# A change to a kernel

A Trainium2 kernel in raw Bass. Each change is traced through the code before it is run; then its result is given, and at the end why.

## The inputs

From the reference program:

~~~python
kernel_name = 'mk_gnn_ffn_d1_gnn_r8_6d8924'
_drawn_inputs = setup_inputs
def setup_inputs(seed: int=0):
    np.random.seed(seed)
    _w = jnp.asarray
    def _rec_inputs():
        import jax
        import jax.numpy as jnp
        _gk = jax.random.key(seed)
        x = -0.0003713 + 1 * jax.random.normal(jax.random.fold_in(_gk, 1), (6250, 256), jnp.float32)
        src = jax.random.randint(jax.random.fold_in(_gk, 2), (200000,), 0, 6250, jnp.int32)
        dst = jax.random.randint(jax.random.fold_in(_gk, 3), (200000,), 0, 6250, jnp.int32)
        _o = jnp.argsort(dst, stable=True)
        src = src[_o]
        dst = dst[_o]
        edge_type_8 = jax.random.randint(jax.random.fold_in(_gk, 12), (200000,), 0, 8, jnp.int32)
        return (x, src, dst, edge_type_8)
    x, src, dst, edge_type_8 = _rec_inputs()
    def _L0_gnn_setup():
        import jax, jax.numpy as jnp
        import numpy as np
        N, E, D, R, L = (6250, 31250, 256, 8, 3)
        key = jax.random.key(seed)
        k = jax.random.split(key, 7)
        scale = 1.0 / np.sqrt(D)
        x = jax.random.normal(k[0], (N, D), dtype=jnp.float32)
        edge_index = jax.random.randint(k[1], (2, E), 0, N, dtype=jnp.int64)
        edge_type = jax.random.randint(k[2], (E,), 0, R, dtype=jnp.int64)
        W_rel = jax.random.normal(k[3], (L, R, D, D), dtype=jnp.float32) * scale
        W_root = jax.random.normal(k[4], (L, D, D), dtype=jnp.float32) * scale
        bias = jax.random.normal(k[5], (L, D), dtype=jnp.float32) * 0.02
        return {'x': x, 'edge_index': edge_index, 'edge_type': edge_type, 'W_rel': W_rel, 'W_root': W_root, 'bias': bias}
    _L0_gnn_all = _L0_gnn_setup()
    _L0_gnn_in = {k: v for k, v in _L0_gnn_all.items() if k in ('W_rel', 'W_root', 'bias')}
    del _L0_gnn_all
    def _L0_ffn_setup():
        import jax, jax.numpy as jnp
        import numpy as np
        EPS = 1e-08
        key = jax.random.key(seed)
        kx, kw, kb = jax.random.split(key, 3)
        B, S, K, N = (64, 512, 256, 256)
        x = jax.random.normal(kx, (B, S, K), dtype=jnp.float32)
        bound_w = np.sqrt(6.0 / K) / np.sqrt(1.0 + 5.0)
        weight = jax.random.uniform(kw, (N, K), dtype=jnp.float32, minval=-bound_w, maxval=bound_w)
        bound_b = 1.0 / np.sqrt(K)
        bias = jax.random.uniform(kb, (N,), dtype=jnp.float32, minval=-bound_b, maxval=bound_b)
        return {'x': x, 'weight': weight, 'bias': bias}
    _L0_ffn_all = _L0_ffn_setup()
    _L0_ffn_in = {k: v for k, v in _L0_ffn_all.items() if k in ('weight', 'bias')}
    del _L0_ffn_all
    return {'x': x, 'src': src, 'dst': dst, 'edge_type_8': edge_type_8, 'L0_gnn_W_rel': _L0_gnn_in['W_rel'], 'L0_gnn_W_root': _L0_gnn_in['W_root'], 'L0_gnn_bias': _L0_gnn_in['bias'], 'L0_ffn_weight': _L0_ffn_in['weight'], 'L0_ffn_bias': _L0_ffn_in['bias']}
def setup_inputs(seed=0):
    import zlib
    import numpy as np
    out = dict(_drawn_inputs(seed))
    spreads = {}
    factors = {'L0_gnn_bias': 8.0, 'L0_ffn_bias': 200.0}
    for name, (base, spread) in spreads.items():
        noise = np.random.default_rng([zlib.crc32(name.encode()), seed]).standard_normal(out[name].shape)
        drawn = base * np.exp(spread * noise) if base else spread * noise
        out[name] = jnp.asarray(drawn.astype(out[name].dtype))
    for name, factor in factors.items():
        out[name] = (out[name] * factor).astype(out[name].dtype)
    return out
~~~

## The kernel

This version passes the check below. Parts that the changes do not touch are left out, as marked.

~~~python
from contextlib import ExitStack
import concourse.bass as bass
from concourse import mybir
N, D, E, R, L = 6250, 256, 200000, 8, 3
P = 128
KH = D // P
TILES = -(-N // P)
LAST_ROWS = N - (TILES - 1) * P
NP_ = TILES * P
CH = 3
TE = CH * P
TPG = 9
GROUPS = -(-E // (TE * TPG))
TRIPLES = GROUPS * TPG
CHUNKS = TRIPLES * CH
WIN = 16
SLOTS = P + WIN
BLOCKS = -(-TRIPLES // P)
FULL_BLOCKS = TRIPLES // P
LAST_TRIPLES = TRIPLES - FULL_BLOCKS * P
# ... lines 21 to 24 left out
AHEAD = TPG
# ... lines 26 to 29 left out
FETCHED = GROUPS - 1
# ... lines 31 to 42 left out
LOG_EPS = 1e-8
assert TRIPLES == FULL_TRIPLES + 2 and 0 < TAIL < TE and BLOCKS == FULL_BLOCKS + 1 and TILES == sum(X_TILES)
assert WIN * R == P and GROUPS > TILES and GROUPS % 2 == 0 and (TILES - 1) % SP_UNROLL == 0 and (FETCHED - 1) % SP_UNROLL == 0 and ROW_BYTES == 1 << ROW_SHIFT and 2 * LOADS < SP_ROWS < 3 * LOADS
def gnn_ffn(nc, x, src, dst, etype, w_rel, w_root, gnn_bias, ffn_w, ffn_b, out):
# ... lines 47 to 50 left out
    AX = mybir.AxisListType.X
# ... lines 52 to 57 left out
    with ctx:
        def sb(name, shape, dt):
            return ctx.enter_context(nc.sbuf_tensor(name, shape, dt))
        def at(name, shape, dt, base, offset=0):
            return nc.alloc_sbuf_tensor_at(name, shape, dt, offset=base + offset)
        def sem(name):
            return ctx.enter_context(nc.semaphore(name))
        rows = sb("rows", [P, TPG * CH * D], fp32)
# ... lines 66 to 70 left out
        edge_bytes = BLOCKS * TE * 4
        edges_at = nc.sbuf_base + (-nc.sbuf_base) % 32
        dst_raw = sb("dst_raw", [P, BLOCKS, TE], i32)
        code_f = sb("code_f", [P, BLOCKS, TE], fp32)
        far_at = at("far_at", [QUARTERS, FETCHED * LOADS], i32, edges_at)
        assert FETCHED * LOADS * 4 <= 2 * edge_bytes
        src_raw = at("src_raw", [P, BLOCKS, TE], i32, wrel_at)
        type_raw = at("type_raw", [P, BLOCKS, TE], i32, wrel_at, edge_bytes)
        assert 2 * edge_bytes <= KH * R * D * 4
        src_f = src_raw[:, :, :].bitcast(fp32)
        key_f = dst_raw[:, :, :].bitcast(fp32)
# ... lines 82 to 84 left out
        agg = sb("agg", [P, 2 * KH, R, SLOTS], fp32)
        onehot = sb("onehot", [P, BATCHES, BATCH * CH, P], fp32)
        onehot_x = sb("onehot_x", [P, CH, P], fp32)
        idx = sb("idx", [P, TRIPLES, CH], u32)
        key = sb("key", [P, TRIPLES + AHEAD, CH], fp32)
        code = sb("code", [P, TRIPLES, CH], fp32)
        code_x = sb("code_x", [P, CH], fp32)
        far_rows = sb("far_rows", [P, 2 * D], fp32)
        rows_x = sb("rows_x", [P, CH * D], fp32)
        sums_x = sb("sums_x", [P, KH, P], fp32)
        in_first = sb("in_first", [P, GROUPS], fp32)
        in_second = sb("in_second", [P, GROUPS], fp32)
        place_bc = sb("place_bc", [P, 3, GROUPS], fp32)
# ... lines 98 to 101 left out
        meta_row = sb("meta_row", [1, GROUPS * META], i32)
# ... lines 103 to 107 left out
        one_row = sb("one_row", [1, P], fp32)
        eps_col = sb("eps_col", [P, 1], fp32)
        zero_col = sb("zero_col", [P, 1], fp32)
        ident = sb("ident", [P, P], fp32)
        ident_bf = sb("ident_bf", [P, P], bf16)
# ... lines 113 to 115 left out
        wT = sb("wT", [P, KH, D], fp32)
        wsT = sb("wsT", [P, KH, D], bf16)
        wmax_bc = sb("wmax_bc", [P, D], fp32)
        wmax = sb("wmax", [P, 4], fp32)
        mmax = sb("mmax", [P, 2], fp32)
        x1 = sb("x1", [P, D], fp32)
        mag = sb("mag", [P, D], fp32)
# ... lines 123 to 129 left out
        span = sb("span", [P, 2, BLOCKS], fp32)
        tmin, tmax = span[:, 0, :], span[:, 1, :]
        spare = onehot[0:1, :, :, :].rearrange("p b c n -> p (b c n)")
        span_row = spare[:, 0:2 * TRIPLES]
        span9 = span_row.rearrange("p (m g k) -> p m g k", m=2, k=TPG)
        g_range = spare[:, 2 * TRIPLES:3 * TRIPLES].rearrange("p (g k) -> p g k", k=TPG)
        figures = spare[:, 3 * TRIPLES:3 * TRIPLES + 11 * GROUPS].rearrange("p (f g) -> p f g", g=GROUPS)
        g_f, g_place, g_int = figures[:, 0:6, :], figures[:, 6:9, :], figures[:, 9:11, :].bitcast(i32)
        assert 3 * TRIPLES + 11 * GROUPS <= BATCHES * BATCH * CH * P and FULL_BLOCKS * P == 512
        g_meta = meta_row[:, :].rearrange("p (g m) -> p g m", m=META)
        by_tile = sb("by_tile", [TILES, GROUPS], fp32)
        tile_f = sb("tile_f", [TILES, 3], fp32)
        w_raw = sb("w_raw", [P, KH, D], fp32)
        w_sgn = sb("w_sgn", [P, KH, D], bf16)
        diag = sb("diag", [P, KH, P], fp32)
        ones = sb("ones", [P, P], fp32)
        banks = [ctx.enter_context(nc.psum_tensor(f"bank{i}", [P, 512], fp32)) for i in range(8)]
        seg = [banks[i][:, 0:D].rearrange("p (h n) -> p h n", h=KH) for i in range(3)]
        out_ps = banks[3][:, 0:D]
# ... lines 149 to 154 stand in the diff
        nextT_ps = banks[7][:, 0:D].rearrange("p (h n) -> p h n", h=KH)
        next_ps = banks[7][:, D:2 * D]
        mag_ps = banks[7][:, 0:D].rearrange("p (h n) -> p h n", h=KH)
        sgn_ps = banks[7][:, D:D + P].bitcast(bf16).rearrange("p (h n) -> p h n", h=KH)
        x_loaded = [sem(f"x_loaded{c}") for c in range(XCHUNKS)]
        src_padded = sem("src_padded")
        edges_padded = sem("edges_padded")
        x_padded = sem("x_padded")
        src_loaded = sem("src_loaded")
        dst_loaded = sem("dst_loaded")
# ... lines 165 to 167 left out
        ident_ready = sem("ident_ready")
# ... lines 169 to 171 left out
        key_ready = sem("key_ready")
        turned = sem("turned")
# ... lines 174 to 181 left out
        meta_ready = sem("meta_ready")
        place_turned = sem("place_turned")
        place_loaded = sem("place_loaded")
# ... lines 185 to 198 left out
        ffn_loaded = sem("ffn_loaded")
        w_ready = sem("w_ready")
        w_transposed = sem("w_transposed")
        w_taken = sem("w_taken")
# ... lines 203 to 212 left out
        agg_zeroed = sem("agg_zeroed")
        x_tile_loaded = sem("x_tile_loaded")
        xT_ps_ready = sem("xT_ps_ready")
        xT_ready = sem("xT_ready")
# ... lines 217 to 223 left out
        group_done = sem("group_done")
# ... lines 225 to 250 left out
        FULL_EDGES = FULL_BLOCKS * P * TE
        REST = FULL_TRIPLES - FULL_BLOCKS * P
# ... lines 253 to 263 left out
        def _(sp):
# ... lines 265 to 268 left out
            for c, (lo, hi) in enumerate(x_chunks):
# ... lines 270 to 274 left out
            def load_edges(to, of, landed):
                sp.dma_start(to[:, 0:FULL_BLOCKS, :], of[0:FULL_EDGES].rearrange("(b p e) -> p b e", p=P, e=TE)).then_inc(landed, 16)
                sp.dma_start(to[0:REST, FULL_BLOCKS, :], of[FULL_EDGES:FULL_TRIPLES * TE].rearrange("(p e) -> p e", e=TE)).then_inc(landed, 16)
                sp.dma_start(to[REST:REST + 1, FULL_BLOCKS, 0:TAIL], of[FULL_TRIPLES * TE:E].unsqueeze(0)).then_inc(landed, 16)
            load_edges(dst_raw, dst, dst_loaded)
            sp.dma_start(dst_raw[REST:REST + 1, FULL_BLOCKS, TAIL:TE], dst[E - (TE - TAIL):E].unsqueeze(0)).then_inc(dst_loaded, 16)
            sp.dma_start(dst_raw[REST + 1:REST + 2, FULL_BLOCKS, :], dst[E - TE:E].unsqueeze(0)).then_inc(dst_loaded, 16)
            for c, (lo, hi) in enumerate(x_chunks):
                sp.wait_ge(xn_ready, hi)
                sp.dma_start(tables[0][lo * P:hi * P, :].rearrange("(t p) d -> p t d", p=P), x_in[:, lo:hi, :]).then_inc(first_stored, 16)
            load_edges(type_raw, etype, types_loaded)
            sp.dma_start(w_raw[:, :, :], ffn_w.rearrange("(h p) k -> p h k", p=P)).then_inc(ffn_loaded, 16)
            sp.dma_start(bias_bc[:, :, :], gnn_bias.unsqueeze(0).to_broadcast([P, L, D])).then_inc(biases_loaded, 16)
            sp.dma_start(fbias_bc[:, :], ffn_b.unsqueeze(0).to_broadcast([P, D])).then_inc(biases_loaded, 16)
            sp.wait_ge(turned, 11)
# ... lines 290 to 300 left out
            def multiplied(layer, g):
                if not isinstance(g, int):
                    sp.wait_ge(agg_added, g * TPG + (layer * TRIPLES + 3 - TPG))
# ... lines 304 to 324 left out
            load_tile(GROUPS - 1, TILES - 1)
            for layer in range(1, L):
                sp.wait_ge(out_ready, layer * GROUPS + 1)
# ... lines 328 to 347 left out
        def _(pool):
# ... lines 349 to 353 left out
            def iota_to(to, of, pattern, base, by_partition):
                step(pool.iota(of, pattern=pattern, base=base, channel_multiplier=by_partition))
                step(pool.tensor_copy(to, of))
            pool.memset(src_raw[:, FULL_BLOCKS, :], 0).then_inc(src_padded, 1)
            pool.memset(dst_raw[:, FULL_BLOCKS, :], 0).then_inc(edges_padded, 1)
            pool.memset(type_raw[:, FULL_BLOCKS, :], NO_TYPE).then_inc(edges_padded, 1)
            step(pool.memset(ident[:, :], 1.0))
            step(pool.affine_select(ident[:, :], ident[:, :], pattern=[[1, P]], compare_op=ALU.is_equal,
                                    fill=0.0, base=0, channel_multiplier=-1))
            pool.tensor_copy(ident_bf[:, :], ident[:, :]).then_inc(ident_ready, 1)
            pool.wait_ge(src_loaded, 16 * 5)
            pool.tensor_copy(src_f, src_raw[:, :, :]).then_inc(src_ready, 1)
            iota_to(tile_code[:, :], iota_i[:, :], [[P * R, TILES], [1, R]], 0, 0)
            iota_to(node_code[:, :], iota_i[:, 0:P], [[R, P]], 0, 0)
            iota_to(own_place[:, :], iota_i[:, 0:1], [[0, 1]], 0, 1)
            iota_to(tile_f[:, 0:1], iota_i[0:TILES, 0:1], [[0, 1]], P, P)
            iota_to(tile_f[:, 1:2], iota_i[0:TILES, 0:1], [[0, 1]], 1, 1)
            iota_to(g_f[:, 0, :], iota_i[0:1, 0:GROUPS], [[1, GROUPS]], 0, 0)
# ... lines 372 to 377 stand in the diff
                    pool.wait_ge(first_stored, 16 * XCHUNKS)
                else:
                    pool.wait_ge(stored, 16 * TILES * layer + 16)
                for g in range(GROUPS):
                    for k in range(TPG if g < GROUPS - 1 else TPG - 1):
                        n = layer * TRIPLES + g * TPG + k
                        if n >= TPG:
                            pool.wait_ge(seg_ready, n - TPG + 1)
                        for j in range(CH - 1 if k == TPG - 1 and (layer < L - 1 or g % 2) else CH):
                            s = (k * CH + j) * D
# ... lines 388 to 392 left out
        def _(pe):
# ... lines 394 to 399 left out
            def products(to, of, hot, k=0, hot_k=0, far=None):
                for h in range(KH):
                    for j in range(CH):
                        s = (k * CH + j) * D + h * P
                        row = of[:, s:s + P]
                        if far is not None and j == CH - 1:
                            row = far_rows[:, far * D + h * P:far * D + (h + 1) * P]
                        last = nc.tensor.matmul(to[:, h, :], row, hot[:, hot_k * CH + j, :], start=(j == 0), stop=(j == CH - 1))
                return last
            def far_landed(layer, g, b):
                if layer < L - 1:
                    pe.wait_ge(gathered[TPG - 1], g * (16 * (CH - 1)) + (layer * FETCHED + 1) * (16 * (CH - 1)))
# ... lines 412 to 415 left out
                pe.wait_ge(gathered[TPG - 1], g * (16 * CH - 8) + (layer * FETCHED * 16 * (CH - 1) + 16 * CH - 8 * b))
# ... lines 417 to 419 left out
            def rows_of(layer, g, k, b=None):
                if k < TPG - 1:
                    pe.wait_ge(gathered[k], (g + layer * GROUPS) * (16 * CH) + 16 * CH)
                else:
                    far_landed(layer, g, b)
            def extra_products(layer, g, more):
                with pe.If(more > 0):
                    transform(layer, g + layer * GROUPS)
# ... lines 428 to 454 left out
            def turn(gg):
# ... lines 456 to 458 left out
                for h in range(KH):
                    last = nc.tensor.transpose(xT_ps[:, h, :], x_tile[:, h * P:(h + 1) * P], ident[:, :])
                last.then_inc(xT_ps_ready, 1)
            def transform(layer, count):
                with pe.If(pe.snap(owed, min_val=0, max_val=1) > 0):
                    pe.wait_ge(rel_loaded, 32 * (layer + 1))
                    pe.wait_ge(agg_ready, count + 1)
                    pe.wait_ge(group_done, count + 1)
                    pe.sem_inc(pe_mark, 1)
                    def multiply(half):
                        for r in range(R):
                            for h in range(KH):
                                last = nc.tensor.matmul(out_ps, agg[:, half * KH + h, r, 0:P], wrel[:, h, r * D:(r + 1) * D],
# ... lines 472 to 481 left out
            def group(layer, g, late=None):
                gg = g + layer * GROUPS
# ... lines 484 to 487 left out
                for k in range(TPG):
                    n = g * TPG + (layer * TRIPLES + k)
# ... lines 490 to 523 left out
                    if layer == 0 and k == TPG - 3:
                        pe.wait_ge(root_loaded, 16 * L)
                        pe.wait_ge(xT_ready, gg + 1)
# ... lines 527 to 530 left out
            pe.wait_ge(ident_ready, 1)
            def turn_edges(of, first_bank):
                for j in range(CH):
                    for b in range(FULL_BLOCKS):
                        last = nc.tensor.transpose(banks[first_bank + j][:, b * P:(b + 1) * P], of[:, b, j * P:(j + 1) * P], ident[:, :])
                    last.then_inc(turned, 1)
            def turn_last(of, bank, first):
                for j in range(CH):
                    c = first + j * LAST_TRIPLES
                    last = nc.tensor.transpose(banks[bank][:, c:c + LAST_TRIPLES], of[0:LAST_TRIPLES, FULL_BLOCKS, j * P:(j + 1) * P],
                                               ident[0:LAST_TRIPLES, 0:LAST_TRIPLES])
                return last
            pe.wait_ge(src_ready, 1)
            turn_edges(src_f, 0)
            turn_last(src_f, 3, 0).then_inc(turned, 1)
            pe.wait_ge(idx_ready, 1)
            pe.wait_ge(span_ready, 1)
            for m in range(2):
                for b in range(FULL_BLOCKS):
                    nc.tensor.matmul(banks[3 + 4 * m][0:1, b * P:(b + 1) * P], span[:, m, b:b + 1], ident[:, :], start=True, stop=True)
                last = nc.tensor.matmul(banks[6][0:1, m * LAST_TRIPLES:(m + 1) * LAST_TRIPLES], span[:, m, FULL_BLOCKS:BLOCKS],
                                        ident[:, 0:LAST_TRIPLES], start=True, stop=True)
            last.then_inc(span_turned, 1)
# ... lines 554 to 581 stand in the diff
                    pe.wait_ge(fin_ready, done + 1)
                    pe.wait_ge(acc_set, done + 1)
                    pe.sem_inc(pe_mark, 1)
                    for h in range(KH):
                        last = nc.tensor.transpose(nextT_ps[:, h, :], new_x[:, h * P:(h + 1) * P], ident[:, :])
                    last.then_inc(nextT_ps_ready, 1)
                    return
                pe.wait_ge(sgn_ready, t + 1)
                pe.wait_ge(mag_ready, t + 1)
                pe.sem_inc(pe_mark, 1)
                for h in range(KH):
                    nc.tensor.transpose(sgn_ps[:, h, :], sgn[:, h * P:(h + 1) * P], ident_bf[:, :])
                for h in range(KH):
                    last = nc.tensor.transpose(mag_ps[:, h, :], mag[:, h * P:(h + 1) * P], ident[:, :])
                last.then_inc(mag_transposed, 1)
            def multiply_ended(layer, t):
                if layer < L - 1:
                    pe.wait_ge(nextT_ready, t + (layer * TILES + 1))
                    pe.sem_inc(pe_mark, 1)
                    nc.tensor.matmul(next_ps, one_row[:, :], bias_bc[0:1, layer + 1, :], start=True, stop=False)
                    for h in range(KH):
                        last = nc.tensor.matmul(next_ps, nextT[:, h, :], wroot[:, layer + 1, h, :], start=False, stop=(h == KH - 1))
                    last.then_inc(next_ready, 1)
                    return
                pe.wait_ge(sgnT_ready, t + 1)
                pe.wait_ge(magT_ready, t + 1)
                pe.sem_inc(pe_mark, 1)
                for h in range(KH):
                    nc.tensor.matmul(lns_ps, magT[:, h, :], wT[:, h, :], start=(h == 0), stop=(h == KH - 1))
                for h in range(KH):
# ... lines 612 to 617 stand in the diff
                with pe.Fori(1, TILES) as t:
                    _, (start, end) = nc.values_load_multi_w_load_instructions(
                        end_row[0:1, ds(t, 2)], engines=[PE], min_val=0, max_val=GROUPS)
                    with pe.If(end > start):
                        with pe.Fori(start, end) as g:
                            group(layer, g, (start + 1, t - 1))
                    with pe.Else():
                        transform(layer, end + layer * GROUPS)
                        pe.reg_mov(owed, 0)
                        turn_ended(layer, t - 1)
                        multiply_ended(layer, t - 1)
                    pe.sem_inc(pe_mark, 1)
                transform(layer, (layer + 1) * GROUPS)
# ... lines 631 to 634 left out
        def _(act):
# ... lines 636 to 640 left out
            act.dma_start(src_raw[:, 0:FULL_BLOCKS, :], src[0:FULL_EDGES].rearrange("(b p e) -> p b e", p=P, e=TE)).then_inc(src_loaded, 16)
            act.dma_start(src_raw[0:REST, FULL_BLOCKS, :], src[FULL_EDGES:FULL_TRIPLES * TE].rearrange("(p e) -> p e", e=TE)).then_inc(src_loaded, 16)
            act.dma_start(src_raw[REST:REST + 1, FULL_BLOCKS, 0:TAIL], src[FULL_TRIPLES * TE:E].unsqueeze(0)).then_inc(src_loaded, 16)
            act.dma_start(src_raw[REST:REST + 1, FULL_BLOCKS, TAIL:TE], src[E - (TE - TAIL):E].unsqueeze(0)).then_inc(src_loaded, 16)
            act.dma_start(src_raw[REST + 1:REST + 2, FULL_BLOCKS, :], src[E - TE:E].unsqueeze(0)).then_inc(src_loaded, 16)
            for c, (lo, hi) in enumerate(x_chunks):
                act.wait_ge(var_ready, c + 1)
                nc.scalar.activation(moments[:, lo:hi, 1:2], moments[:, lo:hi, 1:2], ACT.Sqrt, bias=eps_col[:, :]).then_inc(std_ready, 1)
                act.wait_ge(shift_ready, c + 1)
                for t in range(lo, hi):
                    nc.scalar.activation(x_in[:, t, :], x_in[:, t, :], ACT.Identity, bias=shift[:, t, :],
                                         scale=moments[:, t, 1:2]).then_inc(xn_ready, 1)
            act.wait_ge(span_turned, 1)
            for m in range(2):
# ... lines 655 to 682 stand in the diff
                    act.dma_start(far_row(q * LOADS + first + m, b), far_from(layer, start)).then_inc(far_by_act[layer][b], 16)
            def fetch_first(layer, g, b):
                if not isinstance(g, int):
                    act.wait_ge(agg_added, g * TPG + (layer * TRIPLES + 3 - TPG))
                    act.sem_inc(act_mark, 1)
                fetch_quarter(layer, g, b, QUARTERS - 2, SP_ROWS % LOADS)
            def fetch_second(layer, g, b):
                fetch_quarter(layer, g, b, QUARTERS - 1, 0)
            def fetch_ahead(layer, g, part):
                with act.If(g < FETCHED - 1):
# ... lines 693 to 698 left out
            def group(layer, g, late=None):
                gg = g + layer * GROUPS
                act.wait_ge(out_ready, gg + 1)
                act.sem_inc(act_mark, 1)
                nc.scalar.copy(agg[:, ds((g + 1) % 2 * KH, KH), :, :].rearrange("p h r s -> p (h r s)"),
                               zero_col[:, :].to_broadcast([P, KH * R * SLOTS])).then_inc(agg_zeroed, 1)
# ... lines 705 to 707 left out
                if layer == 0:
                    act.wait_ge(xT_ps_ready, gg + 2)
                    act.sem_inc(act_mark, 1)
                    nc.scalar.copy(xT[:, :, :], xT_ps).then_inc(xT_ready, 1)
# ... lines 712 to 722 left out
            def next_sums(layer, t):
# ... lines 724 to 726 left out
                nc.scalar.copy(sums_of(t), next_ps).then_inc(acc_set, 1)
            def ended(layer, t, last=False):
                if layer < L - 1:
# ... lines 730 to 732 left out
                    nc.scalar.copy(nextT[:, :, :], nextT_ps).then_inc(nextT_ready, 1)
# ... lines 734 to 746 left out
            def turned_tile(t):
                act.wait_ge(mag_transposed, t + 1)
                act.sem_inc(act_mark, 1)
                nc.scalar.copy(magT[:, :, :], mag_ps).then_inc(magT_ready, 1)
                nc.scalar.copy(sgnT[:, :, :], sgn_ps).then_inc(sgnT_ready, 1)
# ... lines 752 to 762 left out
            def finish_sums(layer, t, end):
                done = t + layer * TILES
                act.wait_ge(group_done, end + (layer * GROUPS + 2))
                act.wait_ge(stored, done * 16 + 16)
                act.sem_inc(act_mark, 1)
                nc.scalar.activation(new_x[:, :], sums_of(t), ACT.Relu).then_inc(fin_ready, 1)
                act.wait_ge(fin_ready, done + 1)
                act.sem_inc(act_mark, 1)
                act.dma_start(tables[(layer + 1) % 2][ds(t * P, P), :], new_x[:, :]).then_inc(stored, 16)
            for layer in range(L):
# ... lines 773 to 778 stand in the diff
                    fetch_second(layer, 0, 0)
                first = act.value_load(end_row[0:1, 1:2], min_val=1, max_val=GROUPS)
                with act.Fori(0, first) as g:
                    group(layer, g)
                if layer < L - 1:
                    finish_sums(layer, 0, first)
                with act.Fori(1, TILES) as t:
                    _, (start, end) = nc.values_load_multi_w_load_instructions(
                        end_row[0:1, ds(t, 2)], engines=[SCALAR], min_val=0, max_val=GROUPS)
                    with act.If(end > start):
# ... lines 789 to 808 left out
        def _(dve):
# ... lines 810 to 812 left out
            def chained(ins):
                steps[0] += 1
                ins.then_inc(prep_step, 1)
                dve.wait_ge(prep_step, steps[0])
# ... lines 817 to 819 left out
            nc.vector.memset(one_row[:, :], 1.0)
# ... lines 821 to 824 left out
            dve.sem_inc(group_done, 2)
# ... lines 826 to 836 left out
            def scales(c):
                lo, hi = x_chunks[c]
                dve.wait_ge(std_ready, c + 1)
                nc.vector.reciprocal(moments[:, lo:hi, 1:2], moments[:, lo:hi, 1:2]).then_inc(inv_ready, 1)
                dve.wait_ge(inv_ready, c + 1)
                nc.vector.scalar_tensor_tensor(shift[:, lo:hi, :], moments[:, lo:hi, 0:1], -1.0, moments[:, lo:hi, 1:2],
                                               ALU.mult, ALU.mult).then_inc(shift_ready, 1)
# ... lines 844 to 848 left out
            for j in range(CH):
                dve.wait_ge(turned, j + 1)
                nc.vector.tensor_copy(idx[:, 0:FULL_BLOCKS * P, j], banks[j][:, :]).then_inc(idx_taken, 1)
            dve.wait_ge(turned, CH + 1)
            nc.vector.tensor_copy(idx[:, FULL_BLOCKS * P:TRIPLES, :],
                                  banks[3][:, 0:CH * LAST_TRIPLES].rearrange("p (j t) -> p t j", j=CH)).then_inc(idx_ready, 1)
            dve.wait_ge(dst_loaded, 16 * 5)
            nc.vector.tensor_reduce(tmin, dst_raw[:, :, :], axis=AX, op=ALU.min)
            chained(nc.vector.tensor_reduce(tmax, dst_raw[:, :, :], axis=AX, op=ALU.max))
            dve.sem_inc(span_ready, 1)
# ... lines 859 to 868 stand in the diff
            chained(nc.vector.tensor_reduce(g_f[:, 1, :], least9, axis=AX, op=ALU.min))
            chained(nc.vector.tensor_reduce(g_f[:, 2, :], most9, axis=AX, op=ALU.max))
            chained(nc.vector.tensor_tensor(g_range, most9, least9, ALU.subtract))
            chained(nc.vector.tensor_reduce(g_f[:, 3, :], g_range, axis=AX, op=ALU.max))
            chained(nc.vector.tensor_tensor(g_f[:, 5, :], g_f[:, 2, :], g_f[:, 1, :], ALU.subtract))
            chained(nc.vector.tensor_single_scalar(g_f[:, 4, :], g_f[:, 3, :], float(WIN), ALU.is_lt))
            chained(nc.vector.scalar_tensor_tensor(g_place[:, 2, :], g_f[:, 5, :], float(P), g_f[:, 4, :], ALU.is_lt, ALU.mult))
            chained(nc.vector.tensor_copy(g_meta[:, :, 0:TPG], least9))
            chained(nc.vector.tensor_single_scalar(g_meta[:, :, 0:TPG], g_meta[:, :, 0:TPG], P - 1, ALU.bitwise_and))
            chained(nc.vector.tensor_copy(g_int, g_f[:, 1:3, :]))
            chained(nc.vector.tensor_single_scalar(g_meta[:, :, TPG + 2], g_int[:, 0, :], P - 1, ALU.bitwise_and))
            chained(nc.vector.tensor_copy(g_place[:, 1, :], g_meta[:, :, TPG + 2]))
            chained(nc.vector.tensor_copy(g_place[:, 0, :], g_f[:, 1, :]))
            chained(nc.vector.tensor_single_scalar(g_int, g_int, 7, ALU.arith_shift_right))
            chained(nc.vector.tensor_copy(g_meta[:, :, TPG + 1], g_int[:, 0, :]))
            chained(nc.vector.tensor_tensor(g_int[:, 1, :], g_int[:, 1, :], g_int[:, 0, :], ALU.subtract))
            chained(nc.vector.tensor_single_scalar(g_int[:, 1, :], g_int[:, 1, :], 1.0, ALU.add))
# ... lines 886 to 892 stand in the diff
            dve.reg_mov(spread, 0)
            def make_onehots(g, b):
                return nc.vector.tensor_tensor(
                    onehot[:, b, :, :], place_ps.unsqueeze(1).to_broadcast([P, BATCH * CH, P]),
                    key[:, ds(g * TPG + b * BATCH, BATCH), :].rearrange("p t c -> p (t c)").unsqueeze(2).to_broadcast([P, BATCH * CH, P]),
                    ALU.is_equal)
            dve.wait_ge(place_loaded, 1)
            nc.vector.scalar_tensor_tensor(in_first[:, :], place_bc[:, 1, :], own_place[:, :], place_bc[:, 2, :], ALU.is_le, ALU.mult)
            nc.vector.scalar_tensor_tensor(in_second[:, :], place_bc[:, 1, :], own_place[:, :], place_bc[:, 2, :], ALU.is_gt, ALU.mult)
            chained(nc.vector.scalar_tensor_tensor(by_tile[:, :], place_bc[0:TILES, 0, :], tile_f[:, 0:1], by_tile[:, :], ALU.is_lt, ALU.mult))
            chained(nc.vector.tensor_reduce(tile_f[:, 2:3], by_tile[:, :], axis=AX, op=ALU.max))
            chained(nc.vector.tensor_tensor(tile_f[:, 2:3], tile_f[:, 2:3], tile_f[:, 1:2], ALU.max))
            dve.sem_inc(ends_ready, 1)
            dve.wait_ge(ends_turned, 1)
            nc.vector.tensor_copy(end_row[0:1, 1:TILES + 1], banks[6][0:1, 0:TILES]).then_inc(ends_loaded, 1)
            dve.wait_ge(keys_taken, 2)
            nc.vector.tensor_copy(place_ps, iota_i[:, 0:P]).then_inc(place_ready, 1)
# ... lines 910 to 929 stand in the diff
            def held(g):
                if not isinstance(g, int):
                    dve.sem_inc(dve_mark, 1)
            def extra_tiles(layer, g, first, more):
                gg = g + layer * GROUPS
                with dve.If(more > 0):
                    groups = dve.snap(spread, min_val=0, max_val=1 << 20)
                    dve.wait_ge(rows_landed, groups + 1)
                    dve.wait_ge(group_done, gg + 2)
                    dve.sem_inc(dve_mark, 1)
                    def spread_far(b):
                        nc.vector.tensor_copy(rows[:, (TPG * CH - 1) * D:], far_rows[:, ds(b * D, D)]).then_inc(far_spread, 1)
# ... lines 942 to 950 left out
                    with dve.Fori(0, more * (TPG * R)) as i:
# ... lines 952 to 955 left out
                        nc.vector.tensor_copy(rows_x[:, :], rows[:, ds(k * (CH * D), CH * D)]).then_inc(rows_x_ready, 1)
                        nc.vector.tensor_scalar(code_x[:, :], code[:, ds(k + g * TPG, 1), :].rearrange("p o c -> p (o c)"),
                                                tile_code[:, ds(tile * R + r, 1)], None, ALU.subtract).then_inc(code_x_ready, 1)
# ... lines 959 to 961 left out
                        nc.vector.tensor_tensor(onehot_x[:, :, :], node_code[:, :].unsqueeze(1).to_broadcast([P, CH, P]),
                                                code_x[:, :].unsqueeze(2).to_broadcast([P, CH, P]), ALU.is_equal).then_inc(onehot_x_ready, 1)
# ... lines 964 to 968 left out
                        nc.vector.tensor_tensor(sums_of(tile), extra_out, sums_of(tile), ALU.add).then_inc(acc_x_added, 1)
# ... lines 970 to 974 left out
            def group(layer, g, late=None):
                gg = g + layer * GROUPS
                _, places = nc.values_load_multi_w_load_instructions(
                    meta_row[0:1, ds(g * META, TPG)], engines=[DVE], min_val=0, max_val=P - 1,
                    skip_runtime_bounds_check_because="each was masked to a place in a tile")
# ... lines 980 to 985 left out
                dve.wait_ge(agg_zeroed, gg + 1)
                held(g)
                for k in range(TPG):
                    n = g * TPG + (layer * TRIPLES + k)
# ... lines 990 to 992 left out
                    window = agg[:, half, :, ds(places[k], WIN)]
                    def add_triple():
                        nc.vector.tensor_tensor(window, seg[k % 3].rearrange("p h (r w) -> p h r w", r=R), window, ALU.add).then_inc(agg_added, 1)
                    if k < TPG - 1 or isinstance(g, int) and g < GROUPS - 1:
# ... lines 997 to 999 left out
                    else:
                        with dve.If(g < GROUPS - 1):
# ... lines 1002 to 1006 left out
                    if late and k < BATCH:
                        with dve.If(g < late[0]):
                            if k == 0:
                                dve.wait_ge(group_done, late[0] + (layer * GROUPS + 1))
# ... lines 1011 to 1014 left out
                dve.wait_ge(agg_added, g * TPG + (layer * TRIPLES + TPG + 3))
                held(g)
                nc.vector.tensor_tensor(agg[:, half, :, 0:WIN], agg[:, half, :, 0:WIN], agg[:, half, :, P:SLOTS], ALU.add).then_inc(agg_ready, 1)
                dve.wait_ge(group_done, gg + 2)
                if layer == 0:
                    dve.wait_ge(root_ready, gg + 1)
                    held(g)
                    nc.vector.tensor_tensor(sums_of(root), root_ps, sums_of(root), ALU.add).then_inc(root_used, 1)
# ... lines 1023 to 1025 left out
                nc.vector.scalar_tensor_tensor(sums_of(first), out_ps, in_first[:, ds(g, 1)], sums_of(first), ALU.mult, ALU.add)
                nc.vector.scalar_tensor_tensor(sums_of(first + 1), out_ps, in_second[:, ds(g, 1)], sums_of(first + 1),
                                               ALU.mult, ALU.add).then_inc(group_done, 1)
# ... lines 1029 to 1032 left out
            def normalise(t):
# ... lines 1034 to 1036 left out
                nc.vector.scalar_tensor_tensor(x1[:, :], sums_of(t), 0.0, xres[:, :], ALU.max, ALU.add).then_inc(x1_ready, 1)
# ... lines 1038 to 1043 left out
            def magnitudes(t):
                dve.wait_ge(std_ready, t + (XCHUNKS + 1))
                dve.sem_inc(dve_mark, 1)
                nc.vector.reciprocal(moments[:, TILES, 1:2], moments[:, TILES, 1:2]).then_inc(inv_ready, 1)
                dve.wait_ge(inv_ready, t + (XCHUNKS + 1))
                dve.sem_inc(dve_mark, 1)
                nc.vector.tensor_scalar(z[:, :], x1[:, :], moments[:, TILES, 0:1], moments[:, TILES, 1:2],
                                        ALU.subtract, ALU.mult).then_inc(z_ready, 1)
                dve.wait_ge(z_ready, t + 1)
                dve.sem_inc(dve_mark, 1)
                link(t, 0, nc.vector.scalar_tensor_tensor(mag[:, :], z[:, :], -1.0, z[:, :], ALU.mult, ALU.max))
            def scaled(t):
                link(t, 1, nc.vector.tensor_scalar(mag[:, :], mag[:, :], LOG_EPS, None, ALU.add))
                link(t, 2, nc.vector.reduce_max(mmax[:, 0:1], mag[:, :], AX))
                link(t, 3, nc.vector.reciprocal(mmax[:, 1:2], mmax[:, 0:1]))
                nc.vector.tensor_scalar(mag[:, :], mag[:, :], mmax[:, 1:2], None, ALU.mult).then_inc(mag_ready, 1)
                link(t, 4, nc.vector.tensor_tensor(x1[:, :], x1[:, :], fbias_bc[:, :], ALU.add))
            def result(t):
                dve.wait_ge(osgn_ready, t + 1)
                dve.sem_inc(dve_mark, 1)
                link(t, 5, nc.vector.scalar_tensor_tensor(z[:, :], lns_ps, mmax[:, 0:1], wmax_bc[:, :], ALU.mult, ALU.mult))
                link(t, 6, nc.vector.tensor_tensor(z[:, :], z[:, :], osgn[:, :], ALU.mult))
                dve.wait_ge(out_stored, t * 16 + 16)
                dve.sem_inc(dve_mark, 1)
                nc.vector.tensor_tensor(res[:, :], z[:, :], x1[:, :], ALU.add).then_inc(out_done, 1)
            def tile_end(t):
                normalise(t)
# ... lines 1071 to 1081 stand in the diff
            with dve.Fori(1, TILES) as t:
                _, (start, end) = nc.values_load_multi_w_load_instructions(
                    end_row[0:1, ds(t, 2)], engines=[DVE], min_val=0, max_val=GROUPS)
                with dve.If(end > start):
                    with dve.Fori(start, end) as g:
                        group(L - 1, g, (start + 1, t - 1))
                with dve.Else():
                    dve.wait_ge(group_done, end + ((L - 1) * GROUPS + 2))
                    dve.sem_inc(dve_mark, 1)
                    tile_end(t - 1)
                dve.sem_inc(dve_mark, 1)
            dve.wait_ge(group_done, L * GROUPS + 2)
# ... lines 1094 to 1096 left out
def kernel(**inputs):
# ... lines 1098 to 1107 left out
    for i, (shape, dtype) in enumerate(_OUTS):
# ... lines 1109 to 1114 left out
~~~

## The check

Each version is built for the chip and then run in the instruction-level simulator with its race detector on. The run must end, and the outputs must be finite and agree with the reference within bounds. A version can fail by a data race, a semaphore race, a deadlock, NaN or inf, wrong values, a read of memory that it has not written, or a refusal by the build. The simulator fills memory that was never written with NaN and refuses most reads of bytes that still belong to an earlier tile. The race detector takes semaphore waits and drains, with what follows from them, as order. Queue order serves between TensorE's matmuls and transposes, except in the row-tile case below; on another engine it does not order a compute instruction's write after an earlier compute instruction's read, whatever the distance. It also counts as data races, when nothing orders them, two engines on one PSUM bank and 32-partition quadrant, reads included; two matmuls from different row tiles of one tiling mode into one bank and quadrant; and two Pool instructions in which different Q7 cores both read or both write the same 16 partitions, the cores being counted from each operand's start partition. A wait on an engine's compute instruction covers its earlier compute instructions. Most reads of SBUF or PSUM bytes last written under another tensor's name are refused, padding included.

## Change 1, to the kernel above

~~~diff
--- before.py
+++ after.py
@@ -149,6 +149,7 @@
         place_ps = banks[4][:, 0:P]
         extra_ps = banks[5][:, 0:D].rearrange("p (h n) -> p h n", h=KH)
         extra_out = banks[5][:, D:2 * D]
+        w_sgn_ps = banks[5][:, 0:D].bitcast(bf16)
         lns_ps, lns_sign_ps = banks[5][:, 0:D], banks[5][:, D:2 * D]
         xT_ps = banks[6][:, 0:D].rearrange("p (h n) -> p h n", h=KH)
         root_ps = banks[6][:, D:2 * D]
@@ -372,6 +373,7 @@
             iota_to(by_tile[:, :], iota_i[0:TILES, 0:GROUPS], [[1, GROUPS]], 1, 0)
             step(pool.iota(iota_i[:, 0:P], pattern=[[1, P]], base=0, channel_multiplier=0))
             pool.sem_inc(iota_ready, 1)
+            pool.memset(agg[:, :, :, :], 0.0).then_inc(agg_zeroed, 1)
             pool.wait_ge(idx_ready, 1)
             for layer in range(L):
                 if layer == 0:
@@ -554,28 +556,29 @@
             pe.wait_ge(span_taken, 1)
             pe.wait_ge(code_ready, 1)
             turn_edges(code_f[:, :, :], 4)
+            pe.wait_ge(meta_ready, 1)
+            nc.tensor.matmul(banks[3][:, 0:3 * GROUPS], one_row[:, :], g_place.rearrange("p f g -> p (f g)"), start=True, stop=True).then_inc(place_turned, 1)
             pe.wait_ge(idx_taken, CH)
             pe.wait_ge(key_ready, 1)
             turn_edges(key_f, 0)
             turn_last(code_f[:, :, :], 7, 0)
             turn_last(key_f, 7, CH * LAST_TRIPLES).then_inc(turned, 1)
-            pe.wait_ge(meta_ready, 1)
-            place_turned_ps = banks[3][:, 0:3 * GROUPS]
-            nc.tensor.matmul(place_turned_ps, one_row[:, :], g_place.rearrange("p f g -> p (f g)"), start=True, stop=True).then_inc(place_turned, 1)
             pe.wait_ge(ends_ready, 1)
             nc.tensor.matmul(banks[6][0:1, 0:TILES], tile_f[:, 2:3], ident[0:TILES, 0:TILES], start=True, stop=True).then_inc(ends_turned, 1)
             pe.wait_ge(keys_taken, 2)
-            pe.wait_ge(place_loaded, 1)
-            pe.wait_ge(w_ready, 1)
-            for m in range(KH):
-                for kh in range(KH):
-                    nc.tensor.transpose(banks[m][:, kh * P:(kh + 1) * P], w_raw[:, m, kh * P:(kh + 1) * P], ident[:, :])
-                    nc.tensor.transpose(banks[2 + m][:, :].bitcast(bf16)[:, kh * P:(kh + 1) * P],
-                                        w_sgn[:, m, kh * P:(kh + 1) * P], ident_bf[:, :])
-                last = nc.tensor.matmul(banks[7][:, m * P:(m + 1) * P], ones[:, :], diag[:, m, :], start=True, stop=True)
-            last.then_inc(w_transposed, 1)
-            pe.wait_ge(w_taken, 1)
             pe.wait_ge(ends_loaded, 1)
+            def turn_weights():
+                pe.wait_ge(w_ready, 1)
+                pe.wait_ge(group_done, GROUPS + 2)
+                pe.wait_ge(xT_ready, GROUPS)
+                for m in range(KH):
+                    for kh in range(KH):
+                        nc.tensor.transpose(banks[6][:, m * D + kh * P:m * D + (kh + 1) * P], w_raw[:, m, kh * P:(kh + 1) * P], ident[:, :])
+                        nc.tensor.transpose(w_sgn_ps[:, m * D + kh * P:m * D + (kh + 1) * P],
+                                            w_sgn[:, m, kh * P:(kh + 1) * P], ident_bf[:, :])
+                    last = nc.tensor.matmul(banks[5][:, D + m * P:D + (m + 1) * P], ones[:, :], diag[:, m, :], start=True, stop=True)
+                last.then_inc(w_transposed, 1)
+                pe.wait_ge(w_taken, 1)
             def turn_ended(layer, t):
                 if layer < L - 1:
                     done = t + layer * TILES
@@ -612,6 +615,8 @@
                     last = nc.tensor.matmul(lns_sign_ps, sgnT[:, h, :], wsT[:, h, :], start=(h == 0), stop=(h == KH - 1))
                 last.then_inc(lns_ready, 1)
             for layer in range(L):
+                if layer == 1:
+                    turn_weights()
                 first = pe.value_load(end_row[0:1, 1:2], min_val=1, max_val=GROUPS)
                 with pe.Fori(0, first) as g:
                     group(layer, g)
@@ -655,28 +660,24 @@
                 nc.scalar.copy(span_row[:, m * TRIPLES:m * TRIPLES + FULL_BLOCKS * P], banks[3 + 4 * m][0:1, :])
                 last = nc.scalar.copy(span_row[:, m * TRIPLES + FULL_BLOCKS * P:(m + 1) * TRIPLES], banks[6][0:1, m * LAST_TRIPLES:(m + 1) * LAST_TRIPLES])
             last.then_inc(span_taken, 1)
-            for a, (to, bank) in enumerate(((code, 4), (key, 0))):
-                for j in range(CH):
-                    act.wait_ge(turned, 5 + a * CH + j)
-                    nc.scalar.copy(to[:, 0:FULL_BLOCKS * P, j], banks[bank + j][:, :])
-                    if a == 1:
-                        nc.scalar.copy(key[:, TRIPLES:TRIPLES + AHEAD, j], banks[bank + j][:, 0:AHEAD])
+            for j in range(CH):
+                act.wait_ge(turned, 5 + j)
+                nc.scalar.copy(code[:, 0:FULL_BLOCKS * P, j], banks[4 + j][:, :])
+            act.wait_ge(place_turned, 1)
+            nc.scalar.copy(place_bc[:, :, :].rearrange("p f g -> p (f g)"), banks[3][:, 0:3 * GROUPS]).then_inc(place_loaded, 1)
+            for j in range(CH):
+                act.wait_ge(turned, 5 + CH + j)
+                nc.scalar.copy(key[:, 0:FULL_BLOCKS * P, j], banks[j][:, :])
+                nc.scalar.copy(key[:, TRIPLES:TRIPLES + AHEAD, j], banks[j][:, 0:AHEAD])
             act.wait_ge(turned, 11)
             for a, to in enumerate((code, key)):
                 cols = banks[7][:, a * CH * LAST_TRIPLES:(a + 1) * CH * LAST_TRIPLES]
                 nc.scalar.copy(to[:, FULL_BLOCKS * P:TRIPLES, :], cols.rearrange("p (j t) -> p t j", j=CH)).then_inc(keys_taken, 1)
-            act.wait_ge(place_turned, 1)
-            nc.scalar.copy(place_bc[:, :, :].rearrange("p f g -> p (f g)"), banks[3][:, 0:3 * GROUPS]).then_inc(place_loaded, 1)
             act.wait_ge(biases_loaded, 32)
             act.wait_ge(first_stored, 16 * XCHUNKS)
             nc.scalar.copy(acc[:, :, :], bias_bc[:, 0:1, :].to_broadcast([P, TILES + 1, D])).then_inc(acc_set, 1)
-            act.wait_ge(w_transposed, 1)
-            for m in range(KH):
-                nc.scalar.copy(wT[:, :, m * P:(m + 1) * P], banks[m][:, 0:D].rearrange("p (h n) -> p h n", h=KH))
-                nc.scalar.copy(wsT[:, :, m * P:(m + 1) * P],
-                               banks[2 + m][:, :].bitcast(bf16)[:, 0:D].rearrange("p (h n) -> p h n", h=KH))
-            nc.scalar.copy(wmax_bc[:, :], banks[7][:, 0:D]).then_inc(w_taken, 1)
             act.wait_ge(ends_loaded, 1)
+            act.wait_ge(agg_zeroed, 1)
             act.wait_ge(far_at_ready, 1)
             def fetch_quarter(layer, g, b, q, first):
                 for m, start in enumerate(far_starts(SCALAR, g, q, first, LOADS)):
@@ -773,6 +774,10 @@
                 if layer == L - 1:
                     act.dma_start(xres[:, :], x[0:P, :]).then_inc(x_res_loaded, 16)
                 if layer == 1:
+                    act.wait_ge(w_transposed, 1)
+                    nc.scalar.copy(wT[:, :, :].rearrange("p h (m n) -> p m h n", m=KH), banks[6][:, :].rearrange("p (m h n) -> p m h n", m=KH, h=KH))
+                    nc.scalar.copy(wsT[:, :, :].rearrange("p h (m n) -> p m h n", m=KH), w_sgn_ps.rearrange("p (m h n) -> p m h n", m=KH, h=KH))
+                    nc.scalar.copy(wmax_bc[:, :], banks[5][:, D:2 * D]).then_inc(w_taken, 1)
                     act.wait_ge(stored, 16 * TILES * layer + 16)
                 if layer < L - 1:
                     fetch_first(layer, 0, 0)
@@ -859,10 +864,6 @@
             dve.wait_ge(types_loaded, 16 * 3)
             nc.vector.scalar_tensor_tensor(code_f[:, :, :], dst_raw[:, :, :], float(R), type_raw[:, :, :], ALU.mult, ALU.add).then_inc(code_ready, 1)
             dve.wait_ge(code_ready, 1)
-            chained(nc.vector.scalar_tensor_tensor(key_f, type_raw[:, :, :], float(WIN), dst_raw[:, :, :], ALU.mult, ALU.add))
-            for b in range(BLOCKS):
-                last = nc.vector.tensor_scalar(key_f[:, b, :], key_f[:, b, :], span[:, 0, b:b + 1], None, ALU.subtract)
-            last.then_inc(key_ready, 1)
             dve.wait_ge(iota_ready, 1)
             dve.wait_ge(span_taken, 1)
             least9, most9 = span9[:, 0, :, :], span9[:, 1, :, :]
@@ -886,7 +887,10 @@
             chained(nc.vector.scalar_tensor_tensor(g_meta[:, :, TPG + 2], g_place[:, 2, :], 0.0, g_int[:, 1, :], ALU.is_equal, ALU.mult))
             chained(nc.vector.tensor_single_scalar(g_meta[:, :, TPG], g_f[:, 0, :], float(TILES), ALU.min))
             dve.sem_inc(meta_ready, 1)
-            nc.vector.memset(agg[:, :, :, :], 0.0).then_inc(agg_zeroed, 1)
+            chained(nc.vector.scalar_tensor_tensor(key_f, type_raw[:, :, :], float(WIN), dst_raw[:, :, :], ALU.mult, ALU.add))
+            for b in range(BLOCKS):
+                last = nc.vector.tensor_scalar(key_f[:, b, :], key_f[:, b, :], span[:, 0, b:b + 1], None, ALU.subtract)
+            last.then_inc(key_ready, 1)
             extras = dve.alloc_register("dve_extras")
             dve.reg_mov(extras, 0)
             spread = dve.alloc_register("dve_spread")
@@ -910,20 +914,6 @@
             dve.wait_ge(place_ready, 1)
             for b in range(BATCHES):
                 make_onehots(0, b).then_inc(onehot_ready, 1)
-            dve.wait_ge(ffn_loaded, 16)
-            chained(nc.vector.memset(ones[:, :], 1.0))
-            for h in range(KH):
-                chained(nc.vector.tensor_single_scalar(w_sgn[:, h, :], w_raw[:, h, :], 0.0, ALU.is_lt))
-                chained(nc.vector.scalar_tensor_tensor(w_sgn[:, h, :], w_raw[:, h, :], 0.0, w_sgn[:, h, :], ALU.is_gt, ALU.subtract))
-                chained(nc.vector.scalar_tensor_tensor(mag[:, :], w_raw[:, h, :], -1.0, w_raw[:, h, :], ALU.mult, ALU.max))
-                chained(nc.vector.tensor_scalar(w_raw[:, h, :], mag[:, :], LOG_EPS, None, ALU.add))
-                chained(nc.vector.reduce_max(wmax[:, h:h + 1], w_raw[:, h, :], AX))
-                chained(nc.vector.reciprocal(wmax[:, 2 + h:3 + h], wmax[:, h:h + 1]))
-                chained(nc.vector.tensor_scalar(w_raw[:, h, :], w_raw[:, h, :], wmax[:, 2 + h:3 + h], None, ALU.mult))
-            dve.wait_ge(ident_ready, 1)
-            for h in range(KH):
-                last = nc.vector.tensor_scalar(diag[:, h, :], ident[:, :], wmax[:, h:h + 1], None, ALU.mult)
-            last.then_inc(w_ready, 1)
             dve.wait_ge(far_at_loaded, 16)
             nc.vector.tensor_single_scalar(far_at[:, :], far_at[:, :], ROW_SHIFT, ALU.arith_shift_left).then_inc(far_at_ready, 1)
             dve.wait_ge(ends_loaded, 1)
@@ -1071,11 +1061,29 @@
                 magnitudes(t)
                 scaled(t)
                 result(t)
+            def output_weights():
+                dve.wait_ge(ffn_loaded, 16)
+                chained(nc.vector.memset(ones[:, :], 1.0))
+                for h in range(KH):
+                    chained(nc.vector.tensor_single_scalar(w_sgn[:, h, :], w_raw[:, h, :], 0.0, ALU.is_lt))
+                    chained(nc.vector.scalar_tensor_tensor(w_sgn[:, h, :], w_raw[:, h, :], 0.0, w_sgn[:, h, :], ALU.is_gt, ALU.subtract))
+                    chained(nc.vector.scalar_tensor_tensor(mag[:, :], w_raw[:, h, :], -1.0, w_raw[:, h, :], ALU.mult, ALU.max))
+                    chained(nc.vector.tensor_scalar(w_raw[:, h, :], mag[:, :], LOG_EPS, None, ALU.add))
+                    chained(nc.vector.reduce_max(wmax[:, h:h + 1], w_raw[:, h, :], AX))
+                    chained(nc.vector.reciprocal(wmax[:, 2 + h:3 + h], wmax[:, h:h + 1]))
+                    chained(nc.vector.tensor_scalar(w_raw[:, h, :], w_raw[:, h, :], wmax[:, 2 + h:3 + h], None, ALU.mult))
+                dve.wait_ge(ident_ready, 1)
+                for h in range(KH):
+                    last = nc.vector.tensor_scalar(diag[:, h, :], ident[:, :], wmax[:, h:h + 1], None, ALU.mult)
+                last.then_inc(w_ready, 1)
             for layer in range(L - 1):
                 dve.wait_ge(acc_set, layer * TILES + 1)
                 for g in range(GROUPS):
                     group(layer, g)
+                    if layer == 0 and g == GROUPS // 2:
+                        output_weights()
             dve.wait_ge(acc_set, (L - 1) * TILES + 1)
+            dve.wait_ge(w_taken, 1)
             first = dve.value_load(end_row[0:1, 1:2], min_val=1, max_val=GROUPS)
             with dve.Fori(0, first) as g:
                 group(L - 1, g)
~~~

### Trace

1. Hunks in order.
 - `w_sgn_ps`: bf16 view of bank 5, columns 0 to D.
 - Pool: `memset(agg)` with `agg_zeroed`, after `iota_ready`.
 - PE preparation: the place matmul (bank 3) moves before the key transposes. The waits on `place_loaded` and `w_taken` go. Weight transposes become `turn_weights`, in banks 5 and 6.
 - PE loop: the call at layer 1.
 - ACT preparation: the `place_bc` copy goes between code and key copies. Weight copies leave. A wait `agg_zeroed` >= 1 comes in.
 - ACT, layer 1: copies to `wT`, `wsT`, `wmax_bc`.
 - DVE: the `key_f` block follows `meta_ready`, and the `agg` memset goes. The weight preparation becomes `output_weights`, after group 29 of layer 0. A `w_taken` wait precedes layer 2.

2. Sizes: TE = 384, GROUPS = 58, TRIPLES = 522, TILES = 49, BLOCKS = 5, LAST_TRIPLES = 10. `w_sgn_ps` has 512 bf16 columns; the highest slice is 256 + 128 to 512. Bank 6 is filled to 512 fp32 and the diag products take columns 256 to 511 of bank 5. All fit one bank each. No SBUF is added.

3. Pool memset. Can `agg_zeroed` be met by two sources? Pool gives 1; ACT's group 0 gives 2 through its copy. DVE waits `gg + 1`. ACT passes `act.wait_ge(agg_zeroed, 1)` before any group, so its increments and its write to half 1 follow Pool's. DVE's group 0 waits for 1 before touching `agg`. PE reads `agg` after `agg_ready`. The memset starts at partition 0, so each Q7 core keeps its own 16 partitions, and SBUF is legal for Pool. It waits for nothing itself. Closed.

4. Moved place matmul. Bank 3 held the last source indices, read by DVE under `idx_ready`, and the first span row, read by ACT under `span_taken`. PE has waited for both. `g_place` is complete at `meta_ready`, through chained instructions. It lives in `onehot`; DVE writes that only in `make_onehots`, after `dve.wait_ge(place_loaded, 1)`, and the matmul's read precedes `place_turned`. Closed.

5. Is there a cycle? DVE gives `meta_ready`, then `key_ready`. PE asks in that order. ACT takes codes (`turned` 5, 6, 7), then `place_turned`, then keys (8, 9, 10), then 11. PE produces code, place, key, last in the same order. No cycle.

6. Bank 6 after the move: the `ends_turned` matmul overwrites bank 6, whose code columns ACT reads. `ends_ready` follows DVE's `place_loaded` wait. The place copy still comes after all three code copies on ACT, and a wait on a compute instruction covers the engine's earlier compute ones. Closed by `act.wait_ge(place_turned, 1)` standing after the code loop. Had the place copy come first, this would race.

7. Removed PE wait on `place_loaded`: the first `out_ps` write in bank 3 must follow ACT's place read. PE waits `keys_taken` 2, set by ACT's copies from bank 7, later than the place copy and the key copies from banks 0 to 2. DVE's `place_ps` write to bank 4 also waits on `keys_taken` 2. Removed `w_taken` wait: banks 0 to 3 and 7 no longer carry weights, so nothing is left to protect there.

8. `key_f` moved: it overwrites `dst_raw`. Its earlier readers on DVE are tmin, tmax (chained) and code_f (`code_ready` waited). The per-block subtraction follows the chained product. The loads that replace these bytes follow `turned` 11 at `sp.wait_ge(turned, 11)`; the exact load lines are left out, but `turned` 11 still comes after the key transposes.

9. `output_weights`. The layer loop on DVE is Python, so `steps[0]` counts continue in issue order. `mag` is written, chained, read, chained, rewritten for h = 1. `w_ready` sits on the last diag write and covers `ones`, `w_sgn` and `w_raw`. PE's transpose of `mag` is layer 2 only. `mag`, `w_raw`, `w_sgn`, `diag`, `ones` are each made by `sb`; whether a left-out line views one of them under another name is not printed.

10. `turn_weights`, bank 6. Is the last reader of layer 0 covered? DVE reads `root_ps` before `group_done`. The count starts at 2 by `dve.sem_inc(group_done, 2)`, so 60 means 58 groups done. ACT reads `xT_ps` each group, waiting `xT_ps_ready` at `gg + 2`. Is the final `xT_ready` 58 or 59? If an extra initial copy existed, 58 would leave the last copy open.

11. Resolving that: the printed `load_tile(GROUPS - 1, TILES - 1)` makes group 57 the last loaded tile, so 58 tiles are turned. The ACT group asks for 59 at group 57, which fits 58 turns plus an offset of one, as with `group_done` and `agg_added`, whose waits also carry offsets. PE needs `xT_ready` `gg + 1` in group gg, which is ACT's copy in the same group. Thus 58 is the last copy. The initial increment's line is left out; the printed counts agree with this reading.

12. Bank 5 in layer 0: `extra_ps` and `extra_out` only. With about 32 edges per node, a triple of 384 spans about 12 nodes, under WIN = 16, and a group about 108, under 128. So the extra branch is not entered. Bank 5's code columns were taken under `keys_taken`.

13. Accumulation bits: each diag matmul has start=True and stop=True, and transposes do not add to one another. The Trainium skill's PSUM page says a first matmul clears bits and not data, so bf16 results in columns 0 to 255 stay. The bf16 slices have even runs, aligned to words.

14. ACT layer 1. `w_transposed` is on the last PE write, so it covers all. `wT[:, h, m*P+n]` takes bank 6 at m*256 + h*128 + n, exactly where PE put (m, kh = h). The patterns have three free dims of shape (2, 2, 128) on both sides; `wsT` is the same. ACT may read bf16 from PSUM. `wmax_bc` takes columns 256 to 511, matching D + m*P.

15. Progress at the boundary: PE needs `w_ready` (DVE group 29), `group_done` 60 and `xT_ready` 58. The final `transform(layer, (layer + 1) * GROUPS)` precedes the call and gives DVE its last output. ACT needs only PE's transposes; PE then needs `w_taken`. DVE's layer 1 needs `acc_set`, coming from layer 0's tile ends before ACT's new wait. No engine waits in a ring. Layer 2 use of `wmax_bc` is behind DVE's `w_taken`, and PE's use of `wT`, `wsT` behind its own.

16. Forecast: no fault stands. The riskiest access is the weight transpose into bank 6 against ACT's last `xT_ps` copy, closed by `pe.wait_ge(xT_ready, GROUPS)` under the count of step 11. What remains is an unseen alias or offset. The version should pass.

Verdict before the run: it passes the check (chance of passing: 82 in 100).

### Result

The version passed the check. It also gave the right result on a Trainium2 chip.

## Why change 1 passed

A near version failed with a data race:

~~~text
RaceCondition: Single-core race (core 0)
WRITE(agg) without proper synchronization with prior op WRITE(agg) which is Pool instruction #28, but this WRITE is only synchronized with Pool instructions through #27.
Prior Instruction I-4551 :  PL Memset out=[dt.float32@agg_set:[[4608, 128], [1, 4608]]] mode=Const constant=0  update:S[agg_zeroed]++1
Current Instruction I-23068 : ACT TensorCopy out=[dt.float32@agg_set:R[Activation_tmp_23077][[4608, 128], [1, 2304]]] in=[dt.float32@zero_col_set:[[1, 128], [0, 2304]]]  update:S[agg_zeroed]++1
~~~

From that version to this one:

~~~diff
--- before.py
+++ after.py
@@ -678,4 +678,5 @@
             nc.scalar.copy(acc[:, :, :], bias_bc[:, 0:1, :].to_broadcast([P, TILES + 1, D])).then_inc(acc_set, 1)
             act.wait_ge(ends_loaded, 1)
+            act.wait_ge(agg_zeroed, 1)
             act.wait_ge(far_at_ready, 1)
             def fetch_quarter(layer, g, b, q, first):
~~~

The easiest place to break was the zeroing of `agg`, moved from DVE to Pool.

Before the change, DVE issued `nc.vector.memset(agg[:, :, :, :], 0.0)` ahead of its `ends_loaded` copy. ACT's `act.wait_ge(ends_loaded, 1)` therefore covered it, since a wait on an engine's compute instruction covers its earlier compute ones (the check's stated rule).

On Pool that cover is gone. DVE's `iota_ready` wait is met by `pool.sem_inc(iota_ready, 1)`, which stands before `pool.memset(agg[:, :, :, :], 0.0)`, so order reaching ACT through DVE stops short of the memset.

The near version lacked only `act.wait_ge(agg_zeroed, 1)`. Its message names the pair: Pool memset I-4551 (Pool #28) and ACT copy I-23068, which was ordered only through Pool #27. The ACT copy writes 2304 of 4608 columns: one half of `agg`.

The added wait stands before any ACT group. It orders the copy into half 1 behind the memset, and makes ACT's first `agg_zeroed` increment the second. DVE's `dve.wait_ge(agg_zeroed, gg + 1)` at group 0 thus means that Pool has finished. That ACT's increment could otherwise meet this DVE wait is likely, not run.

The weight transposes in banks 5 and 6 stand behind `group_done` 60 and `xT_ready` 58.

The trace in hindsight. The forecast was right. Step 3 decided it: it names ACT's wait for 1 and the write to half 1 that follows Pool's memset. It did not say why the wait became necessary, namely that `ends_loaded` covered the old DVE memset.

Step 4 is false in "DVE writes that only in `make_onehots`": `g_f` and `g_place` are views of `onehot`, and DVE's chained figures write them too; only after `meta_ready` is `make_onehots` the remaining printed DVE writer.

Step 11 rested on left-out lines: ACT waits for `xT_ps_ready` 59 at group 57, and where the offset arises is not printed, so "the last copy" at 58 was a guess. Step 9 left open an unseen alias. The simulator found no race in either place; the chip's right result does not prove their ordering.

To carry over. When an initial write moves to another engine, check every later writer whose wait covered it only through the old engine's later instructions, and whether a second incrementer of the same semaphore can meet the first wait.
